# A change to a kernel

A Trainium2 kernel in Tile. Each change is traced through the code before it is run; then its result is given, and at the end why.

## The inputs

The reference program's inputs, by name, type and shape:

~~~text
L0_attn_x: float32 [4, 512, 128]
L0_attn_W_dq: float32 [64, 128]
L0_attn_W_uq: float32 [128, 64]
L0_attn_W_dkv: float32 [64, 128]
L0_attn_W_uk: float32 [128, 64]
L0_attn_W_uv: float32 [128, 64]
L0_attn_W_o: float32 [128, 128]
L0_ffn_router_w: float32 [128, 8]
L0_ffn_w0_kernel: float32 [8, 128, 688]
L0_ffn_w1_kernel: float32 [8, 128, 688]
L0_ffn_wo_kernel: float32 [8, 688, 128]
L1_attn_Wq: float32 [128, 128]
L1_attn_Wk: float32 [128, 128]
L1_attn_Wv: float32 [128, 128]
L1_attn_Wo: float32 [128, 128]
L1_attn_bo: float32 [128]
L1_ffn_Wr1: float32 [128, 32]
L1_ffn_br1: float32 [32]
L1_ffn_Wr2: float32 [32, 8]
L1_ffn_br2: float32 [8]
L1_ffn_Ws1: float32 [128, 512]
L1_ffn_bs1: float32 [512]
L1_ffn_Ws2: float32 [512, 128]
L1_ffn_bs2: float32 [128]
L1_ffn_We1: float32 [8, 128, 512]
L1_ffn_be1: float32 [8, 512]
L1_ffn_We2: float32 [8, 512, 128]
L1_ffn_be2: float32 [8, 128]
~~~

## The kernel

This version passes the check below. Parts that the changes do not touch are left out, as marked.

~~~python
import math
from contextlib import ExitStack
import concourse.bass as bass
import concourse.tile as tile
from concourse import mybir
from concourse.masks import make_identity
from concourse._compat import with_exitstack
F32 = mybir.dt.float32
F32R = mybir.dt.float32r
BF16 = mybir.dt.bfloat16
U32 = mybir.dt.uint32
AF = mybir.ActivationFunctionType
ALU = mybir.AluOpType
AX = mybir.AxisListType
P = 128
B, T, C = 4, 512, 128
NQ = T // P
NH, HD = 16, 8
NBLK = 4
SCALE = 1.0 / math.sqrt(HD)
EPS = 1e-5
NE = 8
BIG = 1e30
MASKED = -(2.0**100)
NG = 4
CAP = 64
SLOTS = NG * CAP
H = 688
NHC = 6
TAIL = H - 5 * P
I = 512
NIC = I // P
LOW = C // 4
def bc(ap, axis, shape):
    return ap.unsqueeze(axis).to_broadcast(shape)
def merge(*streams):
    live = []
    for n, (gen, marks) in enumerate(streams):
        live.append([marks[0][0], n, 0, gen, marks])
    while live:
        it = min(live, key=lambda x: x[:2])
        _, n, k, gen, marks = it
        try:
            next(gen)
        except StopIteration:
            live.remove(it)
            continue
        k += 1
        for (t0, k0), (t1, k1) in zip(marks, marks[1:]):
            if k <= k1 or (t1, k1) == marks[-1]:
                it[0] = t0 + (t1 - t0) * (k - k0) / (k1 - k0)
                break
        it[2] = k
@with_exitstack
def macaron_kernel(
    ctx: ExitStack,
    tc: tile.TileContext,
    x_in,
    W_dq,
    W_uq,
    W_dkv,
    W_uk,
    W_uv,
    W_o,
# ... lines 65 to 86 left out
):
    nc = tc.nc
    const = ctx.enter_context(tc.tile_pool(name="const", bufs=1))
    wpool = ctx.enter_context(tc.tile_pool(name="wpool", bufs=1))
    ln = ctx.enter_context(tc.tile_pool(name="ln", bufs=2))
    dram = ctx.enter_context(tc.tile_pool(name="dram", bufs=1, space=bass.MemoryType.DRAM))
    big = ctx.enter_context(tc.tile_pool(name="big", bufs=3, space=bass.MemoryType.PSUM))
    acc = ctx.enter_context(tc.tile_pool(name="acc", bufs=2, space=bass.MemoryType.PSUM))
    def big_tile(name):
        return big.tile([P, 2, 512], F32, tag="big", name=name)
    def acc_tile(name):
        return acc.tile([P, 512], F32, tag="acc", name=name)
    def raw(ap):
        return ap.bitcast(F32)
# ... lines 101 to 103 left out
    for b in range(B):
        xb = const.tile([P, NQ, C], F32, tag=f"x{b}", name=f"x{b}")
        nc.sync.dma_start(out=xb, in_=x_v[b])
        xs.append(xb)
    rw = const.tile([P, NE], F32, tag="rw", name="rw")
    nc.scalar.dma_start(out=rw, in_=router_w)
    ident = const.tile([P, P], F32, tag="ident", name="ident")
    make_identity(nc, ident)
    ident_h = const.tile([P, P], BF16, tag="ident_h", name="ident_h")
    nc.vector.tensor_copy(ident_h, ident)
    ones_h = const.tile([P, P], BF16, tag="ones_h", name="ones_h")
    nc.vector.memset(ones_h, 1.0)
    upper_h = const.tile([P, P], BF16, tag="upper_h", name="upper_h")
    neg_h = const.tile([P, P], BF16, tag="neg_h", name="neg_h")
    with tc.tile_pool(name="masks", bufs=1) as mp:
        m = mp.tile([P, P], F32, tag="m", name="m_upper")
        nc.gpsimd.memset(m, 1.0)
        nc.gpsimd.affine_select(
            out=m, in_=m, pattern=[[1, P]], compare_op=ALU.is_gt, fill=0.0, base=0, channel_multiplier=-1
        )
        nc.vector.tensor_copy(upper_h, m)
        m = mp.tile([P, P], F32, tag="m2", name="m_neg")
        nc.gpsimd.memset(m, 0.0)
        nc.gpsimd.affine_select(
            out=m, in_=m, pattern=[[-1, P]], compare_op=ALU.is_ge, fill=MASKED, base=0, channel_multiplier=1
        )
        nc.vector.tensor_copy(neg_h, m)
    iota_c = const.tile([P, CAP], F32, tag="iota_c", name="iota_c")
# ... lines 132 to 134 left out
    iota_m = const.tile([P, NE], F32, tag="iota_m", name="iota_m")
# ... lines 136 to 138 left out
    base_r = const.tile([P, 2 * NG, NE], F32, tag="base_r", name="base_r")
    nc.gpsimd.iota(
        base_r.rearrange("p (j g) e -> p j g e", j=2),
        pattern=[[0, 2], [CAP, NG], [SLOTS, NE]],
        base=0,
        channel_multiplier=0,
        allow_small_or_imprecise_dtypes=True,
    )
    mhalf = const.tile([P, NQ], F32, tag="mhalf", name="mhalf")
    nc.gpsimd.memset(mhalf, -0.5)
    def load(ap, rows, cols, name):
        t = const.tile([rows, cols], F32, tag=name, name=name)
        nc.scalar.dma_start(out=t, in_=ap)
        return t
    wr1 = load(Wr1, C, LOW, "wr1")
    br1_t = load(br1.rearrange("(p o) -> p o", o=1), LOW, 1, "br1")
    wr2 = const.tile([LOW + 1, NE], F32, tag="wr2", name="wr2")
    nc.scalar.dma_start(out=wr2[0:LOW, :], in_=Wr2)
    nc.scalar.dma_start(out=wr2[LOW : LOW + 1, :], in_=br2.rearrange("(o e) -> o e", o=1))
    b2 = const.tile([NE + 1, C], F32, tag="b2", name="b2")
    nc.scalar.dma_start(out=b2[0:NE, :], in_=be2)
    nc.scalar.dma_start(out=b2[NE : NE + 1, :], in_=bs2.rearrange("(o c) -> o c", o=1))
    bo_b = const.tile([P, C], F32, tag="bo", name="bo")
    nc.scalar.dma_start(out=bo_b, in_=bo.partition_broadcast(P))
    b1 = const.tile([P, NE + 1, NIC], F32, tag="b1", name="b1")
    wqk0 = [const.tile([P, 2, C], F32R, tag=f"wqk0_{k}", name=f"wqk0_{k}") for k in range(2)]
    wv0 = const.tile([P, C], F32, tag="wv0", name="wv0")
    wqkv1 = const.tile([P, 3, C], F32, tag="wqkv1", name="wqkv1")
    wo1 = const.tile([P, 4, C], F32, tag="wo1", name="wo1")
    def layernorm(b, name):
        st = ln.tile([P, NQ, 6], F32, tag="st", name=f"st_{name}")
        mv = ln.tile([P, NQ, 2], F32, tag="mv", name=f"mv_{name}")
# ... lines 171 to 173 left out
        var = ln.tile([P, NQ], F32, tag="var", name=f"var_{name}")
        nc.vector.tensor_scalar(var, mv[:, :, 1], EPS, None, ALU.add)
        rstd = ln.tile([P, NQ], F32, tag="rstd", name=f"rstd_{name}")
        nc.gpsimd.tensor_tensor(rstd, var, mhalf, ALU.pow)
        xn = ln.tile([P, NQ, C], F32, tag="xn", name=f"xn_{name}")
# ... lines 179 to 183 left out
    def transpose_batch(src, name):
        ps = acc_tile(f"pst_{name}")
        for t in range(NQ):
            nc.tensor.transpose(ps[:, t * P : (t + 1) * P], src[:, t, :], ident)
        return ps
    def split(dst_hi, dst_lo, src, hi_engine="act", lo_engine="dve"):
        if hi_engine == "act":
            nc.scalar.copy(dst_hi, src)
        else:
            nc.vector.tensor_copy(dst_hi, src)
        eng = nc.vector if lo_engine == "dve" else nc.gpsimd
        eng.tensor_tensor(dst_lo, src, raw(dst_hi), ALU.subtract)
    def product3(ps, w_hi, w_lo, x_hi, x_lo, start=True, stop=True):
        nc.tensor.matmul(ps, lhsT=w_hi, rhs=x_hi, start=start, stop=False)
        nc.tensor.matmul(ps, lhsT=w_hi, rhs=x_lo, start=False, stop=False)
        nc.tensor.matmul(ps, lhsT=w_lo, rhs=x_hi, start=False, stop=stop)
    def first_of(dst, val, best, n, pool, name):
        shape = [P, n, NE]
        t = pool.tile(shape, F32, tag="r_eq", name=f"eq_{name}")
        nc.vector.tensor_tensor(t, val, best.to_broadcast(shape), ALU.is_equal)
        nc.vector.tensor_tensor(t, t, bc(iota_m, 1, shape), ALU.mult)
        low = pool.tile([P, n, 1], F32, tag="r_low", name=f"low_{name}")
        nc.vector.tensor_reduce(low, t, AX.X, ALU.min)
        nc.vector.tensor_tensor(dst, bc(iota_m, 1, shape), low.to_broadcast(shape), ALU.is_equal)
    def top2(lg, n, m1, m2, pool, name, again):
        shape = [P, n, NE]
        def tmp(tag, last=NE):
            return pool.tile([P, n, last], F32, tag=tag, name=f"{tag}_{name}")
# ... lines 212 to 228 left out
        nc.vector.tensor_tensor(sel, sel, avail, ALU.add)
        if not again:
            nc.vector.scalar_tensor_tensor(sel, m1, -BIG, sel, ALU.mult, ALU.add)
        mx2 = tmp("r_mx2", 1)
# ... lines 233 to 235 left out
    def halves(h):
        return (2 * h, 2 * h + 1)
    def layer0(l0):
        u8 = l0.enter_context(tc.tile_pool(name="u8", bufs=4))
        u2 = l0.enter_context(tc.tile_pool(name="u2", bufs=20))
        ws = l0.enter_context(tc.tile_pool(name="ws", bufs=1))
        fw = l0.enter_context(tc.tile_pool(name="fw", bufs=2))
        rt = l0.enter_context(tc.tile_pool(name="rt", bufs=1))
        att = l0.enter_context(tc.tile_pool(name="att", bufs=2))
        attc = l0.enter_context(tc.tile_pool(name="attc", bufs=1))
        def wide(name, dt=F32R):
            return u8.tile([P, 4 * T], dt, tag="u8", name=name)
        def row(name, dt=F32):
            return u2.tile([P, T], dt, tag="u2", name=name)
        wh0 = wpool.tile([P, 4, 2, 11, P], F32R, tag="w", name="wh0")
        wd0 = [dram.tile([P, 2 * 11 * P], F32, tag=f"wd{e}", name=f"wd{e}") for e in range(1, NE, 2)]
        def load_w(e):
            r = wide(f"w0raw_{e}", F32)[:, 0 : 11 * P]
            tail = r[:, 10 * P : 11 * P].rearrange("p (u c) -> p u c", u=2)
            nc.gpsimd.memset(tail[:, :, TAIL:64], 0.0)
            for u, w in enumerate((w0_kernel, w1_kernel)):
                nc.sync.dma_start(out=r[:, 5 * u * P : 5 * (u + 1) * P], in_=w[e][:, 0 : 5 * P])
                nc.sync.dma_start(out=tail[:, u, 0:TAIL], in_=w[e][:, 5 * P : H])
            if e % 2:
                w = ws.tile([P, 2, 11, P], F32R, tag="ws", name=f"ws_{e}")
            else:
                w = wh0[:, e // 2]
            dst = w.rearrange("p s k c -> p s (k c)")
            split(dst[:, 0, :], dst[:, 1, :], r)
            if e % 2:
                nc.sync.dma_start(out=wd0[e // 2], in_=raw(dst).rearrange("p s c -> p (s c)"))
            return w
        def reload_w(e, name):
            if e % 2 == 0:
                return wh0[:, e // 2]
            w = ws.tile([P, 2, 11, P], F32R, tag="ws", name=f"ws_{name}_{e}")
            nc.gpsimd.dma_start(out=w.rearrange("p s k c -> p (s k c)"), in_=wd0[e // 2])
            return w
        zero = const.tile([P, NH], F32, tag="zero", name="zero")
        nc.vector.memset(zero, 0.0)
        def small_weights():
            def loaded(ap, rows, cols, name):
                t = row(name)[0:rows, 0:cols]
                nc.scalar.dma_start(out=t, in_=ap)
                return t
            def transposed(t, rows, cols, name):
                ps = acc_tile(f"ps_{name}")
                nc.tensor.transpose(ps[0:cols, 0:rows], t, ident[0:rows, 0:rows])
                return ps[0:cols, 0:rows]
            def product(lhsT, rhs, m, n, name, keep=True):
                ps = acc_tile(f"ps_{name}")
                nc.tensor.matmul(ps[0:m, 0:n], lhsT=lhsT, rhs=rhs, start=True, stop=True)
                return kept(ps[0:m, 0:n], m, n, name) if keep else ps[0:m, 0:n]
            def kept(ps, m, n, name):
                t = row(name)[0:m, 0:n]
                nc.vector.tensor_copy(t, ps)
                return t
            R = 64
            dq = loaded(W_dq, R, C, "dq")
            uq = loaded(W_uq, C, R, "uq")
            uqT = kept(transposed(uq, C, R, "uqT"), R, C, "uqT")
            yield
            split(wqk0[0][:, 0, :], wqk0[0][:, 1, :], product(dq, uqT, C, C, "a", keep=False))
            yield
            aT = product(uqT, dq, C, C, "aT")
            uk = loaded(W_uk, C, R, "uk")
            dkv = loaded(W_dkv, R, C, "dkv")
            keffT = product(uk, aT, R, C, "keffT")
            split(wqk0[1][:, 0, :], wqk0[1][:, 1, :], product(dkv, keffT, C, C, "wk0", keep=False))
            yield
            uv = loaded(W_uv, C, R, "uv")
            wo_l = loaded(W_o, C, C, "wo_l")
            oT = kept(transposed(wo_l, C, C, "oT"), C, C, "oT")
            vf = product(uv, oT, R, C, "vf")
            nc.vector.tensor_copy(wv0, product(dkv, vf, C, C, "wv0p", keep=False))
            yield
            for k, ap in enumerate((Wq, Wk, Wv)):
                nc.vector.tensor_copy(wqkv1[:, k, :], transposed(loaded(ap, C, C, f"l1_{k}"), C, C, f"l1T_{k}"))
            yield
            wo_n = loaded(Wo, C, C, "l1_o")
            for k in range(4):
                four = row(f"four{k}")[:, 0:P]
                nc.vector.tensor_copy(
                    four.rearrange("p (i j) -> p i j", i=4), bc(wo_n[:, 32 * k : 32 * k + 32], 1, [P, 4, 32])
                )
                nc.vector.tensor_copy(wo1[:, k, :], transposed(four, C, C, f"l1T_o{k}"))
            yield
            nb = (NE + 1) * NIC
            b1r = row("b1r")[0:nb, 0:P]
            nc.scalar.dma_start(out=b1r[0 : NE * NIC, :], in_=be1.rearrange("e (k p) -> (e k) p", p=P))
            nc.scalar.dma_start(out=b1r[NE * NIC : nb, :], in_=bs1.rearrange("(k p) -> k p", p=P))
            nc.vector.tensor_copy(b1.rearrange("p e k -> p (e k)"), transposed(b1r, nb, P, "b1T"))
            yield
        def f0_prep(r, h, st):
            name = f"f0_{r}{h}"
            n = 2 * NG
            lg = rt.tile([P, 2, NG, NE], F32, tag="lg", name=f"lg_{name}")
            xns = []
            for i, b in enumerate(halves(h)):
# ... lines 335 to 337 left out
                xnT = row(f"xnT_{name}_{i}")
                nc.scalar.copy(xnT, ps)
                xns.append(xn)
                ps = acc_tile(f"ps_lg_{name}_{i}")
# ... lines 342 to 354 left out
            m12 = rt.tile([P, 2, NG, 2, NE], F32, tag="m12", name=f"m12_{name}")
# ... lines 356 to 359 left out
            W = NG * 2 * NE
            mh = rt.tile([P, 2, W], BF16, tag="mh", name=f"mh_{name}")
# ... lines 362 to 370 left out
            def tmp(tag):
                return rt.tile([P, n, NE], F32, tag=tag, name=f"{tag}_{name}")
# ... lines 373 to 375 left out
            first_n = rt.tile([P, NG, NE], F32, tag="first_n", name=f"first_n_{name}")
            nc.vector.tensor_scalar(first_n, cnt[:, :, 0, :], float(CAP), None, ALU.min)
            nc.vector.tensor_tensor(
                p2.rearrange("p (j g) e -> p j g e", j=2),
# ... lines 380 to 392 left out
            for g in range(NG):
                x2 = row(f"x2_{name}_{g}", F32R).rearrange("p (s t c) -> p s t c", s=2, t=2)
                split(x2[:, 0], x2[:, 1], xns[g // 2][:, 2 * (g % 2) : 2 * (g % 2) + 2, :])
                ds = []
                for j in range(2):
# ... lines 398 to 406 left out
                for s in range(2):
# ... lines 408 to 410 left out
                    for q in range(2):
                        nc.scalar.copy(
                            xe[q][:, s, :, g * CAP : (g + 1) * CAP],
                            ps[:, q * 256 : (q + 1) * 256].rearrange("p (e c) -> p e c", e=4),
# ... lines 415 to 417 left out
            idx = rt.tile([P, n, 2], U32, tag="idx", bufs=2, name=f"idx_{name}")
            gate = rt.tile([P, n, 2], F32, tag="gate", bufs=2, name=f"gate_{name}")
            rowf = rt.tile([P, n, 2], F32, tag="rowf", name=f"rowf_{name}")
# ... lines 421 to 423 left out
                nc.vector.tensor_reduce(rowf[:, :, s : s + 1], p, AX.X, ALU.add)
                nc.vector.scalar_tensor_tensor(kp, kp, 0.5, prob, ALU.mult, ALU.mult)
                nc.vector.tensor_reduce(gate[:, :, s : s + 1], kp, AX.X, ALU.add)
            nc.vector.tensor_copy(idx, rowf)
            st["idx"], st["gate"] = idx, gate
            yield
        def f0_start(r, h, st, first=None):
            name = f"f0_{r}{h}"
            eo_d = dram.tile([NE * SLOTS, C], F32, tag=f"eo{r}{h}", name=f"eo_{name}")
            st["eo"] = eo_d
            def hidden(e, m, w):
                x_hi, x_lo = (st["xe"][e // 4][:, s, e % 4, :] for s in range(2))
                hT = row(f"hT_{name}_{e}_{m}").rearrange("p (k c) -> p k c", k=2)
                ps = big_tile(f"ps_h_{name}_{e}_{m}").rearrange("p u (k c) -> p u k c", k=2)
                parts = [(u, k, 5 * u + 2 * m + k) for u in range(2) for k in range(2) if 2 * m + k < 5]
                if m == 2:
                    parts.append((0, 1, 10))
                for u, k, at in parts:
                    product3(ps[:, u, k, :], w[:, 0, at, :], w[:, 1, at, :], x_hi, x_lo)
                gl = row(f"gl_{name}_{e}_{m}").rearrange("p (k c) -> p k c", k=2)
                nc.scalar.activation(gl, ps[:, 0], AF.Gelu_apprx_tanh)
                if m < 2:
                    nc.vector.tensor_tensor(hT, gl, ps[:, 1], ALU.mult)
                else:
                    nc.vector.tensor_tensor(hT[:, 0, :], gl[:, 0, :], ps[:, 1, 0, :], ALU.mult)
                    nc.vector.tensor_tensor(
                        hT[0:TAIL, 1, :], gl[0:TAIL, 1, :], ps[64 : 64 + TAIL, 0, 1, :], ALU.mult
                    )
                return hT
            def outputs(e, hT):
                wo = fw.tile([P, NHC, C], F32, tag="wo", name=f"wo_{name}_{e}")
                full = (NHC - 1) * P
                nc.sync.dma_start(
                    out=wo[:, 0 : NHC - 1, :], in_=wo_kernel[e, 0:full, :].rearrange("(k p) c -> p k c", p=P)
                )
                nc.sync.dma_start(out=wo[0:TAIL, NHC - 1, :], in_=wo_kernel[e, full:H, :])
                ps = acc_tile(f"ps_o_{name}_{e}")
                for s in range(2):
                    for k in range(NHC):
                        K = P if k < NHC - 1 else TAIL
                        nc.tensor.matmul(
                            ps[:, s * C : (s + 1) * C],
                            lhsT=hT[k // 2][0:K, k % 2, s * P : (s + 1) * P],
                            rhs=wo[0:K, k, :],
                            start=(k == 0),
                            stop=(k == NHC - 1),
                        )
                eo = fw.tile([P, 2, C], F32, tag="eo", name=f"eo_{name}_{e}")
                nc.scalar.copy(eo.rearrange("p s c -> p (s c)"), ps[:, 0 : 2 * C])
                nc.sync.dma_start(
                    out=eo_d[e * SLOTS : (e + 1) * SLOTS, :].rearrange("(s p) c -> p s c", p=P), in_=eo
                )
            todo = [(e, m) for e in range(NE) for m in range(3)]
            hidden_of, ws_of = {}, {}
            pending = []
            def step():
                e, m = todo.pop(0)
                if e not in ws_of:
                    ws_of[e] = first(e) if first else reload_w(e, name)
                hidden_of.setdefault(e, []).append(hidden(e, m, ws_of[e]))
                if m == 2:
                    del ws_of[e]
                    if e + 1 < NE:
                        ws_of[e + 1] = first(e + 1) if first else reload_w(e + 1, name)
                    pending.append(e)
            def flush():
                outputs(pending[0], hidden_of.pop(pending[0]))
                pending.pop(0)
            st["todo"], st["pending"], st["step"], st["flush"] = todo, pending, step, flush
        def f0_steps(st, n):
            for _ in range(n):
                st["step"]()
                if st["pending"] and (len(st["todo"]) % 3 != 0 or not st["todo"]):
                    yield
                    st["flush"]()
                yield
            if not st["todo"]:
                while st["pending"]:
                    st["flush"]()
                    yield
        def f0_tail(r, h, st):
            name = f"f0_{r}{h}"
            for t in range(2 * NQ):
                i = (t % 2) * NG + t // 2
                y = fw.tile([P, 2, C], F32, tag="y2", bufs=2, name=f"y2_{name}_{t}")
                for s in range(2):
                    nc.gpsimd.indirect_dma_start(
                        out=y[:, s, :],
                        out_offset=None,
                        in_=st["eo"],
                        in_offset=bass.IndirectOffsetOnAxis(ap=st["idx"][:, i, s : s + 1], axis=0),
                    )
                xt = xs[2 * h + t // NQ][:, t % NQ, :]
                for s in range(2):
                    nc.vector.scalar_tensor_tensor(
                        xt, y[:, s, :], st["gate"][:, i, s : s + 1], xt, ALU.mult, ALU.add
                    )
                if t % 2:
                    yield
        stacks = [
            [dram.tile([NH * 32, T], F32, tag=f"stack{k}{u}", name=f"stack{k}{u}") for u in range(2)]
            for k in range(2)
        ]
        for k in range(2):
            last = row(f"last{k}")
            if k == 0:
                nc.vector.memset(last, 0.0)
            else:
                one = const.tile([P, 1], F32, tag="row1", name="row1")
                nc.vector.tensor_reduce(
                    one, ident.rearrange("p (h r) -> p h r", r=8)[:, :, 0:2], AX.XY, ALU.add
                )
                nc.vector.tensor_copy(last, one.to_broadcast([P, T]))
            for u in range(2):
                nc.sync.dma_start(
                    out=stacks[k][u].rearrange("(h r) t -> h r t", r=32)[:, 24:32, :], in_=last
                )
        vas = []
        for k in range(2):
            va = attc.tile([P, NQ, NH * 9 + 24], F32, tag=f"va{k}", name=f"va{k}")
# ... lines 544 to 546 left out
        mpad = attc.tile([P, NQ, 4, 32], F32R, tag="mpad", name="mpad")
        nc.vector.tensor_copy(mpad.rearrange("p t i d -> p (t i) d"), bc(zero, 2, [P, NQ * 4, 32]))
        def att_prep(b, st):
            name = f"a0_{b}"
            xn = layernorm(b, name)
            yield
            ps = transpose_batch(xn, name)
            xnT = row(f"xnT_{name}")
            nc.scalar.copy(xnT, ps)
            x2 = [row(f"xT{s}_{name}", F32R) for s in range(2)]
            split(*x2, xnT)
            yield
            for k in range(2):
                ps = acc_tile(f"ps_qk{k}_{name}")
                product3(ps, wqk0[k][:, 0, :], wqk0[k][:, 1, :], *x2)
                parts = [row(f"qk{k}{s}_{name}", F32R) for s in range(2)]
                split(*parts, ps)
                for c, s in enumerate(((0, 1, 0), (0, 0, 1))[k]):
                    nc.sync.dma_start(
                        out=stacks[k][b % 2].rearrange("(h r) t -> h r t", r=32)[:, HD * c : HD * (c + 1), :],
                        in_=raw(parts[s]),
                    )
                yield
            ps = acc_tile(f"ps_v_{name}")
            for t in range(NQ):
                nc.tensor.matmul(
                    ps[:, t * C : (t + 1) * C], lhsT=xnT[:, t * P : (t + 1) * P], rhs=wv0, start=True, stop=True
                )
            nc.vector.tensor_copy(
                vas[b % 2][:, :, 0 : NH * 9].rearrange("p t (h d) -> p t h d", d=9)[:, :, :, 1:9],
                ps.rearrange("p (t h d) -> p t h d", t=NQ, d=HD),
            )
            yield
        def att_load(b, blk, st):
            both = []
            for k in range(2):
                t = row(f"s{k}_{b}_{blk}", F32R)
                nc.gpsimd.dma_start(out=t, in_=stacks[k][b % 2][blk * P : (blk + 1) * P, :])
                both.append(t)
            st[blk] = both
        def quadrant(i):
            return slice(32 * i, 32 * i + 32)
        def maxima(b, blk, st):
            q, k = st[blk]
            name = f"m_{b}_{blk}"
            mneg = att.tile([P, NQ, 4], F32, tag="mneg", name=f"mneg_{name}")
            def part(pair, ts):
                ps = big_tile(f"ps_{name}_{pair}_{ts[0]}")
                at = 0
                for t in ts:
                    nk = (t + 1) * P
                    for u in range(2):
                        rows = quadrant(2 * pair + u)
                        nc.tensor.matmul(
                            ps[:, u, at : at + nk],
                            lhsT=q[rows, t * P : (t + 1) * P],
                            rhs=k[rows, 0:nk],
                            start=True,
                            stop=False,
                        )
                    for u in range(2):
                        nc.tensor.matmul(
                            ps[:, u, at + nk - P : at + nk], lhsT=ident_h, rhs=neg_h, start=False, stop=True
                        )
                    nc.vector.tensor_reduce(
                        mneg[:, t, 2 * pair : 2 * pair + 2], ps[:, :, at : at + nk], AX.X, ALU.max, negate=True
                    )
                    at += nk
            def end():
                split(mpad[:, :, :, 24], mpad[:, :, :, 25], mneg, hi_engine="dve")
                pt = acc_tile(f"pt_{name}")
                for t in range(NQ):
                    nc.tensor.transpose(
                        pt[:, t * P : (t + 1) * P], raw(mpad[:, t, :, :].rearrange("p i d -> p (i d)")), ident
                    )
                nc.vector.tensor_tensor(q, raw(q), pt, ALU.add)
            return [lambda p=p, ts=ts: part(p, ts) for p in range(2) for ts in ((0, 1), (2,), (3,))], end
        AT = {0: 0, 1: 0, 2: P, 3: 0}
        def attend(b, blk, st):
            q, k = st.pop(blk)
            name = f"s_{b}_{blk}"
            va = vas[b % 2]
            po = []
            es_of = {}
            def scores(kcs, pair):
                ps = big_tile(f"ps_{name}_{kcs[0]}_{pair}")
                width = 0
                for kc in kcs:
                    q0 = kc * P
                    for u in range(2):
                        rows = quadrant(2 * pair + u)
                        nc.tensor.matmul(
                            ps[:, u, AT[kc] : AT[kc] + T - q0],
                            lhsT=k[rows, kc * P : (kc + 1) * P],
                            rhs=q[rows, q0:T],
                            start=True,
                            stop=True,
                        )
                    width += T - q0
                es = att.tile([P, 2, T], F32, tag="es", bufs=4, name=f"es_{name}_{kcs[0]}_{pair}")
                nc.scalar.activation(es[:, :, 0:width], ps[:, :, 0:width], AF.Exp, scale=SCALE)
                for kc in kcs:
                    d = es[:, :, AT[kc] : AT[kc] + P]
                    nc.gpsimd.affine_select(
                        out=d,
                        in_=d,
                        pattern=[[0, 2], [1, P]],
                        compare_op=ALU.is_ge,
                        fill=0.0,
                        base=0,
                        channel_multiplier=-1,
                    )
                    es_of[kc, pair] = es
            def values(kc):
                if not po:
                    po.append(acc_tile(f"po_{name}"))
                q0 = kc * P
                for i in range(4):
                    at = 9 * (4 * blk + i)
                    nc.tensor.matmul(
                        po[0][quadrant(i), q0:T],
                        lhsT=va[:, kc, at : at + 32],
                        rhs=es_of[kc, i // 2][:, i % 2, AT[kc] : AT[kc] + T - q0],
                        start=(kc == 0),
                        stop=(kc == NQ - 1),
                    )
            oT = row(f"oT_{name}")
            def end():
                pt = acc_tile(f"pn_{name}")
                for t in range(NQ):
                    nc.tensor.transpose(pt[:, t * P : (t + 1) * P], oT[:, t * P : (t + 1) * P], ident)
                pv = pt.rearrange("p (t i d) -> p t i d", t=NQ, i=4)
                rec = att.tile([P, NQ, 4, 1], F32, tag="rec", name=f"rec_{name}")
                nc.vector.reciprocal(rec, pv[:, :, :, 0:1])
                y = att.tile([P, NQ, 32], F32, tag="y", name=f"y_{name}")
                nc.vector.tensor_tensor(
                    y.rearrange("p t (i d) -> p t i d", d=HD),
                    pv[:, :, :, 1 : 1 + HD],
                    rec.to_broadcast([P, NQ, 4, HD]),
                    ALU.mult,
                )
                to = xs[b][:, :, blk * 32 : (blk + 1) * 32]
                nc.gpsimd.tensor_tensor(to, to, y, ALU.add)
            return scores, values, lambda: nc.scalar.copy(oT, po[0]), end
        ast = [{} for _ in range(B)]
        def att_main(h, fst, steps):
            units = [(b, blk) for b in halves(h) for blk in range(NBLK)]
            def fill(n):
                for _ in range(n):
                    if fst["todo"]:
                        fst["step"]()
            def flush():
                if fst["pending"] and len(fst["todo"]) % 3 != 0:
                    fst["flush"]()
            for b, blk in units[0:2]:
                att_load(b, blk, ast[b])
            parts, end = maxima(*units[0], ast[units[0][0]])
            for part in parts:
                part()
                yield
            end()
            for n, (b, blk) in enumerate(units):
                if n + 2 < len(units):
                    att_load(*units[n + 2], ast[units[n + 2][0]])
                scores, values, copy, last = attend(b, blk, ast[b])
                more = n + 1 < len(units)
                parts, end = maxima(*units[n + 1], ast[units[n + 1][0]]) if more else ([lambda: None] * 6, None)
                for pair in range(2):
                    scores((0,), pair)
                yield
                flush()
                yield
                for pair in range(2):
                    scores((1,), pair)
                yield
                values(0)
                yield
                for pair in range(2):
                    scores((2, 3), pair)
                yield
                parts[0]()
                values(1)
                yield
                parts[1]()
                yield
                parts[2]()
                yield
                values(2)
                values(3)
                copy()
                yield
                for part in parts[3:6]:
                    part()
                    yield
                fill(steps[n] - steps[n] // 2)
                yield
                last()
                if more:
                    end()
                yield
                fill(steps[n] // 2)
                yield
        fst = {(r, h): {} for r in range(2) for h in range(2)}
        def prep(r, h):
            return f0_prep(r, h, fst[r, h])
        def tail(r, h):
            return f0_tail(r, h, fst[r, h])
        def span(gen, *marks):
            return gen, marks
        loaded_w = [load_w(0)]
        def first(e):
            if e + 1 < NE:
                loaded_w.append(load_w(e + 1))
            return loaded_w[e]
        for _ in prep(0, 0):
            pass
        f0_start(0, 0, fst[0, 0], first)
        f0_start(0, 1, fst[0, 1])
        f0_start(1, 0, fst[1, 0])
        f0_start(1, 1, fst[1, 1])
        def steps(r, h, n):
            return f0_steps(fst[r, h], n)
        merge(
            span(steps(0, 0, 24), (0, 0), (50, 32)),
            span(prep(0, 1), (4, 0), (40, 12)),
            span(small_weights(), (6, 0), (30, 8)),
            span(steps(0, 1, 8), (56, 0), (78, 11)),
            span(tail(0, 0), (56.5, 0), (64, 4)),
            span(att_prep(0, ast[0]), (65, 0), (76, 5)),
            span(att_prep(1, ast[1]), (80, 0), (100, 5)),
            span(att_main(0, fst[0, 1], [1] * 8), (78, 0), (170, 126)),
            span(prep(1, 0), (172, 0), (187, 12)),
            span(steps(0, 1, 8), (171, 0), (188, 11)),
            span(tail(0, 1), (190, 0), (195, 4)),
            span(att_prep(2, ast[2]), (195, 0), (206, 5)),
            span(att_prep(3, ast[3]), (210, 0), (230, 5)),
            span(steps(1, 0, 8), (188, 0), (210, 11)),
            span(att_main(1, fst[1, 0], [1] * 8), (210, 0), (302, 126)),
            span(prep(1, 1), (304, 0), (320, 12)),
            span(steps(1, 0, 8), (303, 0), (322, 11)),
            span(tail(1, 0), (325, 0), (340, 4)),
            span(steps(1, 1, 24), (324, 0), (376, 32)),
            span(tail(1, 1), (377, 0), (385, 4)),
        )
    def layer1(l1):
        fp = l1.enter_context(tc.tile_pool(name="f1", bufs=2))
        ap = l1.enter_context(tc.tile_pool(name="at1", bufs=1))
        apc = l1.enter_context(tc.tile_pool(name="at1c", bufs=1))
        w1f = wpool.tile([P, 4 * 2 * 11 * P], F32R, tag="w", name="w1")
        w1 = w1f[:, 0 : (NE + 1) * 2 * I].rearrange("p (e s c) -> p e s c", s=2, c=I)
        w2 = apc.tile([P, NE + 1, NIC, C], F32, tag="w2", name="w2")
        for e in (NE, *range(NE)):
            r = fp.tile([P, I], F32, tag="w1raw", name=f"w1raw_{e}")
            nc.sync.dma_start(out=r, in_=Ws1 if e == NE else We1[e])
            split(w1[:, e, 0, :], w1[:, e, 1, :], r)
            nc.sync.dma_start(
                out=w2[:, e], in_=(Ws2 if e == NE else We2[e]).rearrange("(k p) c -> p k c", p=P)
            )
        state = {}
        def prepare(n):
            b = n % B
            name = f"f1_{n}"
            xn = layernorm(b, name)
            ps = transpose_batch(xn, name)
            xnT = fp.tile([P, T], F32, tag="xnT", name=f"xnT_{name}")
            nc.scalar.copy(xnT, ps)
            x2 = [fp.tile([P, T], F32R, tag=f"xT{s}", name=f"xT{s}_{name}") for s in range(2)]
            split(*x2, xnT)
            ps = acc_tile(f"ps_r1_{name}")
            nc.tensor.matmul(ps[0:LOW, :], lhsT=wr1, rhs=xnT, start=True, stop=True)
            rT = fp.tile([LOW + 1, T], F32, tag="rT", name=f"rT_{name}")
            nc.gpsimd.memset(rT[LOW : LOW + 1, :], 1.0)
            nc.scalar.activation(rT[0:LOW, :], ps[0:LOW, :], AF.Relu, bias=br1_t)
            ps = acc_tile(f"ps_r2_{name}")
            for t in range(NQ):
                nc.tensor.matmul(
                    ps[:, t * NE : (t + 1) * NE],
                    lhsT=rT[:, t * P : (t + 1) * P],
                    rhs=wr2,
                    start=True,
                    stop=True,
                )
            lg = fp.tile([P, NQ, NE], F32, tag="lg", name=f"lg_{name}")
            nc.vector.tensor_copy(lg, ps[:, 0 : NQ * NE].rearrange("p (t e) -> p t e", e=NE))
            m1 = fp.tile([P, NQ, NE], F32, tag="m1", name=f"m1_{name}")
            m2 = fp.tile([P, NQ, NE], F32, tag="m2", name=f"m2_{name}")
            prob = top2(lg, NQ, m1, m2, fp, name, again=False)
            d = fp.tile([P, NQ, NE], F32, tag="d", name=f"d_{name}")
            nc.vector.tensor_tensor(d, m2, m1, ALU.subtract)
            nc.vector.tensor_tensor(d, d, prob, ALU.mult)
            g2 = fp.tile([P, NQ, 1], F32, tag="g2", name=f"g2_{name}")
            nc.vector.tensor_reduce(g2, d, AX.X, ALU.add)
            nc.scalar.activation(g2, g2, AF.Exp, scale=0.5)
            g1 = fp.tile([P, NQ, 1], F32, tag="g1", name=f"g1_{name}")
            nc.vector.tensor_scalar(g1, g2, 1.0, None, ALU.add)
            nc.vector.reciprocal(g1, g1)
            nc.vector.tensor_tensor(g2, g2, g1, ALU.mult)
# ... lines 844 to 846 left out
            w9 = fp.tile([P, NQ, NE + 1], F32, tag="w9", name=f"w9_{name}")
            nc.gpsimd.memset(w9, 1.0)
            nc.vector.tensor_tensor(w9[:, :, 0:NE], m1, m2, ALU.add)
            wh = fp.tile([P, NQ, NE + 1], F32, tag="wh", name=f"wh_{name}")
            nc.vector.tensor_scalar(wh, w9, 0.5, None, ALU.mult)
            ps = acc_tile(f"ps_w_{name}")
            for t in range(NQ):
                nc.tensor.transpose(ps[0 : NE + 1, t * P : (t + 1) * P], wh[:, t, :], ident)
            wT = fp.tile([NE + 1, T], F32, tag="wT", name=f"wT_{name}")
            nc.scalar.copy(wT, ps[0 : NE + 1, :])
            state[n] = x2, wh, wT
        def biases(n):
            b, wT = n % B, state[n][2]
            ps = acc_tile(f"ps_b_{n}")
            for t in range(NQ):
                nc.tensor.matmul(
                    ps[:, t * C : (t + 1) * C], lhsT=wT[:, t * P : (t + 1) * P], rhs=b2, start=True, stop=True
                )
            nc.vector.tensor_tensor(xs[b], xs[b], ps.rearrange("p (t c) -> p t c", c=C), ALU.add)
        def hidden(n, e):
            x2 = state[n][0]
            hT = fp.tile([P, NIC, T], F32, tag="hT", name=f"hT1_{n}_{e}")
            for half in range(NIC // 2):
                ps = big_tile(f"ps_h1_{n}_{e}_{half}")
                for u in range(2):
                    k = 2 * half + u
                    cols = slice(k * P, (k + 1) * P)
                    product3(ps[:, u, :], w1[:, e, 0, cols], w1[:, e, 1, cols], *x2)
                for u in range(2):
                    k = 2 * half + u
                    nc.scalar.activation(hT[:, k, :], ps[:, u, :], AF.Silu, bias=b1[:, e, k : k + 1])
            return hT
        def outputs(n, e, hT):
            b, wh = n % B, state[n][1]
            ps = acc_tile(f"ps_o1_{n}_{e}")
            for t in range(NQ):
                for k in range(NIC):
                    nc.tensor.matmul(
                        ps[:, t * C : (t + 1) * C],
                        lhsT=hT[:, k, t * P : (t + 1) * P],
                        rhs=w2[:, e, k, :],
                        start=(k == 0),
                        stop=(k == NIC - 1),
                    )
            for t in range(NQ):
                nc.vector.scalar_tensor_tensor(
                    xs[b][:, t, :],
                    ps[:, t * C : (t + 1) * C],
                    wh[:, t, e : e + 1],
                    xs[b][:, t, :],
                    ALU.mult,
                    ALU.add,
                )
        diags = []
        for k in range(2):
            dg = apc.tile([P, NBLK, 4, 4, 32], F32, tag=f"diag{k}", name=f"diag{k}")
            nc.gpsimd.memset(dg, 0.0)
            diags.append(dg)
        def attention(b):
# ... lines 906 to 909 left out
            xnT = ap.tile([P, 4, P], F32, tag="xnTa", name=f"xnT_a1_{b}")
            nc.scalar.copy(
                xnT.rearrange("c l (q p) -> c l q p", p=32), ps.rearrange("c (p q l) -> c l q p", q=4, l=4)
            )
            yield
            q = ap.tile([P, 4, C], F32, tag="q", name=f"q_{b}")
            k = ap.tile([P, 4, C], F32, tag="k", name=f"k_{b}")
            v = ap.tile([P, 4, HD, NH], F32, tag="v", name=f"v_{b}")
            for l in range(4):
# ... lines 919 to 925 left out
                )
                nc.scalar.copy(q[:, l, :], ps[:, 0:C])
                nc.scalar.copy(k[:, l, :], ps[:, C : 2 * C])
                nc.scalar.copy(v[:, l, :, :], ps[:, 2 * C : 3 * C].rearrange("p (h d) -> p d h", d=HD))
            yield
            att = ap.tile([P, 4, NH, NH], F32, tag="att", name=f"att_{b}")
            shape = [P, NH, NH, HD]
            for l in range(4):
                pr = ap.tile(shape, F32, tag="pr", bufs=2, name=f"pr_{b}_{l}")
# ... lines 935 to 944 left out
            st = ap.tile([P, 4 * NH, 1], F32, tag="mx1", name=f"mx1_{b}")
# ... lines 946 to 948 left out
            sm = ap.tile([P, 4 * NH, 1], F32, tag="sm1", name=f"sm1_{b}")
# ... lines 950 to 952 left out
            o = ap.tile([P, NH, 4, HD], F32, tag="o", name=f"o_{b}")
            shape = [P, NH, HD, NH]
            for l in range(4):
                pr = ap.tile(shape, F32, tag="pr", bufs=2, name=f"pv_{b}_{l}")
# ... lines 957 to 971 left out
            for i in range(4):
                rows = slice(32 * i, 32 * i + 32)
                nc.scalar.copy(
                    dg[rows, :, :, i, :], ps[rows, :].rearrange("c (k q p) -> c k q p", k=NBLK, q=4)
                )
# ... lines 977 to 989 left out
            yield
        units = [(n, e) for n in range(2 * B) for e in (NE, *range(NE))]
        prepare(0)
        before = hidden(*units[0])
        steps = iter(())
        for u, (n, e) in enumerate(units):
            if e == NE and 0 < n <= B:
                steps = attention(n - 1)
            if e == 0:
                biases(n)
            next(steps, None)
            if e == NE - 1:
                for _ in steps:
                    pass
            if e == NE - 2 and n + 1 < 2 * B:
                prepare(n + 1)
            after = hidden(*units[u + 1]) if u + 1 < len(units) else None
            outputs(n, e, before)
            before = after
            if e == NE - 1 and n >= B:
                nc.sync.dma_start(out=out_v[n - B], in_=xs[n - B])
    with ExitStack() as l0:
        layer0(l0)
    with ExitStack() as l1:
        layer1(l1)
_INS = [
# ... lines 1016 to 1021 left out
_OUTS = [((B, T, C), "float32")]
def kernel(**inputs):
    import numpy as _np
    import concourse.bacc as _bacc
    import concourse.tile as _tile
    from concourse import mybir as _mybir
    from concourse.bass_utils import run_bass_kernel_spmd as _run
    nc = _bacc.Bacc("TRN2", target_bir_lowering=False, num_devices=1)
    arrays, args = {}, []
    for name in _INS:
        a = _np.ascontiguousarray(inputs[name])
        arrays[f"in_{name}_dram"] = a
        args.append(nc.dram_tensor(f"in_{name}_dram", a.shape, _mybir.dt.from_np(a.dtype), kind="ExternalInput").ap())
    for i, (shape, dtype) in enumerate(_OUTS):
        dt = _mybir.dt.from_np(_np.dtype(dtype))
        args.append(nc.dram_tensor(f"out_{i}_dram", shape, dt, kind="ExternalOutput").ap())
    with _tile.TileContext(nc) as tc:
        macaron_kernel(tc, *args)
    r = _run(nc, [arrays], core_ids=[0])
    got = tuple(r.results[0][f"out_{i}_dram"] for i in range(len(_OUTS)))
    return got[0]
~~~

## The check

Each version is built for the chip and then run in the instruction-level simulator with its race detector on. The run must end, and the outputs must be finite and agree with the reference within bounds. A version can fail by a data race, a semaphore race, a deadlock, NaN or inf, wrong values, a read of memory that it has not written, or a refusal by the build. The simulator fills memory that was never written with NaN and refuses most reads of bytes that still belong to an earlier tile. Tile gives a tile its slot at its first write; tiles of one tag take their slots in the order in which the code first writes them, while other ready work may be reordered; a deadlock over slots is found when the kernel is built.

## Change 1, to the kernel above

~~~diff
--- before.py
+++ after.py
@@ -24,6 +24,7 @@
 MASKED = -(2.0**100)
 NG = 4
 CAP = 64
+MANUAL = {mybir.EngineType.PE}
 SLOTS = NG * CAP
 H = 688
 NHC = 6
@@ -458,7 +459,7 @@
                 )
                 nc.sync.dma_start(out=wo[0:TAIL, NHC - 1, :], in_=wo_kernel[e, full:H, :])
                 ps = acc_tile(f"ps_o_{name}_{e}")
-                for s in range(2):
+                def part(s):
                     for k in range(NHC):
                         K = P if k < NHC - 1 else TAIL
                         nc.tensor.matmul(
@@ -468,11 +469,13 @@
                             start=(k == 0),
                             stop=(k == NHC - 1),
                         )
-                eo = fw.tile([P, 2, C], F32, tag="eo", name=f"eo_{name}_{e}")
-                nc.scalar.copy(eo.rearrange("p s c -> p (s c)"), ps[:, 0 : 2 * C])
-                nc.sync.dma_start(
-                    out=eo_d[e * SLOTS : (e + 1) * SLOTS, :].rearrange("(s p) c -> p s c", p=P), in_=eo
-                )
+                    if s == 1:
+                        eo = fw.tile([P, 2, C], F32, tag="eo", name=f"eo_{name}_{e}")
+                        nc.scalar.copy(eo.rearrange("p s c -> p (s c)"), ps[:, 0 : 2 * C])
+                        nc.sync.dma_start(
+                            out=eo_d[e * SLOTS : (e + 1) * SLOTS, :].rearrange("(s p) c -> p s c", p=P), in_=eo
+                        )
+                return [lambda: part(0), lambda: part(1)]
             todo = [(e, m) for e in range(NE) for m in range(3)]
             hidden_of, ws_of = {}, {}
             pending = []
@@ -486,23 +489,28 @@
                     if e + 1 < NE:
                         ws_of[e + 1] = first(e + 1) if first else reload_w(e + 1, name)
                     pending.append(e)
+            half = []
             def flush():
-                outputs(pending[0], hidden_of.pop(pending[0]))
-                pending.pop(0)
+                if not half:
+                    half.extend(outputs(pending[0], hidden_of.pop(pending[0])))
+                half.pop(0)()
+                if not half:
+                    pending.pop(0)
             st["todo"], st["pending"], st["step"], st["flush"] = todo, pending, step, flush
         def f0_steps(st, n):
             for _ in range(n):
                 st["step"]()
-                if st["pending"] and (len(st["todo"]) % 3 != 0 or not st["todo"]):
+                yield
+                if st["pending"] and len(st["todo"]) % 3 != 0:
+                    st["flush"]()
                     yield
-                    st["flush"]()
-                yield
             if not st["todo"]:
                 while st["pending"]:
                     st["flush"]()
                     yield
         def f0_tail(r, h, st):
             name = f"f0_{r}{h}"
+            assert not st["todo"] and not st["pending"], name
             for t in range(2 * NQ):
                 i = (t % 2) * NG + t // 2
                 y = fw.tile([P, 2, C], F32, tag="y2", bufs=2, name=f"y2_{name}_{t}")
@@ -691,10 +699,9 @@
         ast = [{} for _ in range(B)]
         def att_main(h, fst, steps):
             units = [(b, blk) for b in halves(h) for blk in range(NBLK)]
-            def fill(n):
-                for _ in range(n):
-                    if fst["todo"]:
-                        fst["step"]()
+            def fill():
+                if fst["todo"]:
+                    fst["step"]()
             def flush():
                 if fst["pending"] and len(fst["todo"]) % 3 != 0:
                     fst["flush"]()
@@ -710,42 +717,31 @@
                     att_load(*units[n + 2], ast[units[n + 2][0]])
                 scores, values, copy, last = attend(b, blk, ast[b])
                 more = n + 1 < len(units)
-                parts, end = maxima(*units[n + 1], ast[units[n + 1][0]]) if more else ([lambda: None] * 6, None)
-                for pair in range(2):
-                    scores((0,), pair)
-                yield
-                flush()
-                yield
-                for pair in range(2):
-                    scores((1,), pair)
-                yield
-                values(0)
-                yield
-                for pair in range(2):
-                    scores((2, 3), pair)
-                yield
-                parts[0]()
-                values(1)
-                yield
-                parts[1]()
-                yield
-                parts[2]()
-                yield
-                values(2)
-                values(3)
-                copy()
-                yield
-                for part in parts[3:6]:
-                    part()
+                parts, end = maxima(*units[n + 1], ast[units[n + 1][0]]) if more else ([], None)
+                tiles = [((0,), 0), ((0,), 1), ((1,), 0), ((1,), 1), ((2, 3), 0), ((2, 3), 1)]
+                order = "T T M T S M T V S T V S T V V O S H S X S H Y"
+                if not more:
+                    order = order.replace("S ", "").replace("Y", "")
+                kc = 0
+                for what in order.split():
+                    if what == "T":
+                        scores(*tiles.pop(0))
+                    elif what == "M":
+                        flush()
+                    elif what == "S":
+                        parts.pop(0)()
+                    elif what == "V":
+                        values(kc)
+                        kc += 1
+                    elif what == "O":
+                        copy()
+                    elif what == "X":
+                        last()
+                    elif what == "Y":
+                        end()
+                    elif what == "H":
+                        fill()
                     yield
-                fill(steps[n] - steps[n] // 2)
-                yield
-                last()
-                if more:
-                    end()
-                yield
-                fill(steps[n] // 2)
-                yield
         fst = {(r, h): {} for r in range(2) for h in range(2)}
         def prep(r, h):
             return f0_prep(r, h, fst[r, h])
@@ -766,28 +762,29 @@
         f0_start(1, 1, fst[1, 1])
         def steps(r, h, n):
             return f0_steps(fst[r, h], n)
-        merge(
-            span(steps(0, 0, 24), (0, 0), (50, 32)),
+        with tc.manual_schedule(engines=MANUAL):
+            merge(
+            span(steps(0, 0, 24), (0, 0), (50, 40)),
             span(prep(0, 1), (4, 0), (40, 12)),
             span(small_weights(), (6, 0), (30, 8)),
-            span(steps(0, 1, 8), (56, 0), (78, 11)),
+            span(steps(0, 1, 4), (56, 0), (67, 6)),
             span(tail(0, 0), (56.5, 0), (64, 4)),
             span(att_prep(0, ast[0]), (65, 0), (76, 5)),
             span(att_prep(1, ast[1]), (80, 0), (100, 5)),
-            span(att_main(0, fst[0, 1], [1] * 8), (78, 0), (170, 126)),
-            span(prep(1, 0), (172, 0), (187, 12)),
-            span(steps(0, 1, 8), (171, 0), (188, 11)),
-            span(tail(0, 1), (190, 0), (195, 4)),
-            span(att_prep(2, ast[2]), (195, 0), (206, 5)),
-            span(att_prep(3, ast[3]), (210, 0), (230, 5)),
-            span(steps(1, 0, 8), (188, 0), (210, 11)),
-            span(att_main(1, fst[1, 0], [1] * 8), (210, 0), (302, 126)),
-            span(prep(1, 1), (304, 0), (320, 12)),
-            span(steps(1, 0, 8), (303, 0), (322, 11)),
-            span(tail(1, 0), (325, 0), (340, 4)),
-            span(steps(1, 1, 24), (324, 0), (376, 32)),
-            span(tail(1, 1), (377, 0), (385, 4)),
-        )
+            span(att_main(0, fst[0, 1], None), (78, 0), (180, 182)),
+            span(prep(1, 0), (182, 0), (197, 12)),
+            span(steps(0, 1, 4), (181, 0), (192, 12)),
+            span(tail(0, 1), (193, 0), (199, 4)),
+            span(att_prep(2, ast[2]), (199, 0), (210, 5)),
+            span(att_prep(3, ast[3]), (214, 0), (234, 5)),
+            span(steps(1, 0, 4), (198, 0), (209, 6)),
+            span(att_main(1, fst[1, 0], None), (212, 0), (314, 182)),
+            span(prep(1, 1), (316, 0), (332, 12)),
+            span(steps(1, 0, 4), (315, 0), (326, 12)),
+            span(tail(1, 0), (335, 0), (350, 4)),
+            span(steps(1, 1, 24), (336, 0), (386, 40)),
+            span(tail(1, 1), (387, 0), (395, 4)),
+            )
     def layer1(l1):
         fp = l1.enter_context(tc.tile_pool(name="f1", bufs=2))
         ap = l1.enter_context(tc.tile_pool(name="at1", bufs=1))
~~~

### Trace

1. Hunks in order.
 - `MANUAL = {mybir.EngineType.PE}`: a module constant, set after `mybir` is imported.
 - `outputs`: the `s` loop becomes `part(s)`. The acc tile `ps_o` (tag acc, 2 slots), three hT rows (tag u2, 20 slots) and `wo` (2 slots) now live across two calls. `eo` is written in part 1.
 - `flush` with `half`: one part per call.
 - `f0_steps`: new yield pattern. `f0_tail`: an assert.
 - `att_main`: a token string replaces the fixed sequence. `fill()` makes one step.
 - `merge` runs inside `tc.manual_schedule(engines=MANUAL)` with new marks. Tensor instructions there take the written order.

2. Are both halves of `ps_o` valid when copied? Part 0 writes columns 0:128 over six k with `start=(k == 0)`; part 1 writes 128:256 of the same bank. Its start clears the bank's has_written bits, but the Trainium skill's PSUM page says that bits and not data are cleared, and group 0 has already ended. The copy of `ps[:, 0 : 2 * C]` sits under `if s == 1`, after both. The closures bind `ps`, `hT` and `wo` of their own call. Sound.

3. `f0_steps(…, 24)` for (0,0). Expert 0 makes three steps with todo 23, 22, 21; pending becomes [0] at 21, and 21 % 3 is 0, so there is no flush. Todo 20 gives part 0, todo 19 gives part 1 and the pop. Each of experts 1 to 7 thus costs five yields, 3 + 35 = 38; then expert 7 takes two flushes, 40 in all. That matches the mark (50, 40). The last work is called at about t = 48.75, before `tail(0, 0)` at 56.5, so the assert holds there.

4. `steps(0, 1, 4)`: todo 23, 22, 21, then 20 with part 0 issued. It ends with `half` holding part 1 and one acc slot open: five yields against a mark of 6, which is only a time scale. `half` belongs to `f0_start`'s closure, so the next flush resumes the same tile.

5. `att_main` flow for (0,1).
 - Unit 0: the first M issues part 1 (20 % 3 = 2) and pops 0; the second M finds nothing. Two H leave todo 18, pending [1].
 - Unit 1: 18 % 3 = 0, no flush; H H leave 16. Unit 2: M M issue both parts; H H leave 14, pending [2]. Unit 3: both parts; todo 12.
 - Units 4 to 6 repeat this; unit 6 starts at 8, flushes expert 4 and leaves 6.
 - Unit 7: no flush; todo 4, pending [5].
 
 No unit ends between the two parts of one expert.

6. The closing `steps(0, 1, 4)`: todo 3, no flush, pending [5, 6]; todo 2, part 0 of 5; todo 1, part 1 of 5; todo 0, no flush, pending [6, 7]; then four flushes. That is ten yields against a mark of 12, with the last work near t = 189, before `tail(0, 1)` at 193. For (1,0) the same steps run from 315 to about 324, before 335. For (1,1), 40 yields end before 386, and its tail is at 387. No assert fires, and every `eo_d` row is written before the gather reads it.

7. Token string: six T for six `tiles`, six S for six `parts`, four V for kc 0 to 3. The first V comes after the fourth T, so `es_of[0, 0]` and `es_of[0, 1]` exist; the second V also needs T3 and T4; the last two need T5 and T6. The `es` tag has 4 slots: T5 wants a fifth tile, and `values(0)` before it frees two; T6 takes the other. O follows all values, X follows O, Y follows all S. With `more` false the string loses S and Y, so neither an empty `parts` nor `end = None` is called. Yields: 6 + 7·23 + 16 = 183 against mark 182. The final code still runs near 180.6, before 181 and 182.

8. With the tensor queue fixed, could an acc slot be wanted while both owners wait for later matmuls? `ps_o` is open between M and M, with only T and S (tag big) between them in its own stream. `po` is open from the first V to O, with no M or X inside. So this stream holds one. `att_prep(1)` takes acc tiles one at a time, each consumed by scalar or vector before the next, and holds none across a yield; `small_weights` likewise. In step 4's gap, `att_prep(0)` and `end()`'s `pt` use the other slot. Slots come from a free pool, not by rotation. `f0_prep`'s middle is left out; its printed acc use is one tile at a time.

9. Tag u2 in written order. In attention: three units of q and k make 6, oT 1, hT at most 5, gl 1, and `att_prep` 3 + 2, so 18 of 20. In step 6 the hT peak is 3 + 3 + 2 = 8, plus gl, beside `prep(1, 0)`'s rows. The printed ones are xnT and x2; the rest are left out. Early phase: 5 hT, gl and about 5 of `small_weights`, beside `prep(0, 1)`'s rows. No overflow shows.

10. Tag u8, 4 slots: two xe for (0,0), two for (0,1) and a `w0raw`. Could a raw load wait on matmuls queued behind it? `load_w(e + 2)` is called after expert e and holds no tensor instruction. If it must wait for `xe[0]`, that tile is freed by experts up to 3. A raw for expert 4 waits at most for expert 3's products, which precede expert 4's in tensor order. Raw 5 is written after expert 3's last read. No cycle.

11. Tag ws, one slot: reloads for (0,1), (1,0) and (1,1) do not overlap in time, and each odd expert's reload follows the previous odd expert's last read. For `wo`, two slots cover one open expert and the next.

12. Cross-stream data. `att_load(1, 0)` is called at unit 2, index 52, t ≈ 107, after `att_prep(1)`'s last call at 96. `prep(1, 0)` starts at 182 after attention; its last call, 195.75, precedes `steps(1, 0, 4)` at 198. `tail(0, 1)` makes its last updates at 197.5, before `att_prep(2)` at 199. `idx` and `gate` have 2 slots, and at most two are live.

13. Forecast: a pass. The riskiest new access is `ps_o` held open between two flushes while the tensor order is fixed; the pairing of M with M before the first V, and one acc tile at a time elsewhere, close it. What remains is the unseen middle of `f0_prep` holding two acc tiles or many rows, which would make a deadlock over slots.

Verdict before the run: it passes the check (chance of passing: 77 in 100).

### Result

The version passed the check.

## Why change 1 passed

A near version produced NaN or inf:

~~~text
NonfiniteError: eo_f0_01_397 has 2176 nan elements, 13.28125% of the runs that the gather moves
~~~

From that version to this one:

~~~diff
--- before.py
+++ after.py
@@ -511,4 +511,5 @@
         def f0_tail(r, h, st):
             name = f"f0_{r}{h}"
+            assert not st["todo"] and not st["pending"], name
             for t in range(2 * NQ):
                 i = (t % 2) * NG + t // 2
@@ -773,5 +774,5 @@
             span(att_main(0, fst[0, 1], None), (78, 0), (180, 182)),
             span(prep(1, 0), (182, 0), (197, 12)),
-            span(steps(0, 1, 4), (181, 0), (192, 8)),
+            span(steps(0, 1, 4), (181, 0), (192, 12)),
             span(tail(0, 1), (193, 0), (199, 4)),
             span(att_prep(2, ast[2]), (199, 0), (210, 5)),
@@ -780,5 +781,5 @@
             span(att_main(1, fst[1, 0], None), (212, 0), (314, 182)),
             span(prep(1, 1), (316, 0), (332, 12)),
-            span(steps(1, 0, 4), (315, 0), (326, 8)),
+            span(steps(1, 0, 4), (315, 0), (326, 12)),
             span(tail(1, 0), (335, 0), (350, 4)),
             span(steps(1, 1, 24), (336, 0), (386, 40)),
~~~

The place where this could most easily break is the call order of `steps(0, 1, 4)` against `tail(0, 1)`. The gather reads `st["eo"]`, and only code that ran earlier has written it. The rule comes from the code: `merge` calls generators by mark time and extends the last slope past its final count.

The closing steps make ten yields, so the last part of expert 7, which writes its 256 rows of `eo_d`, runs at k = 9. With `(192, 12)` that is 181 + 9·11/12 = 189.25, before the tail's first call at 193. With `(192, 8)` it is 181 + 9·11/8 = 193.375. The tail's first call, with four gathers, then precedes that write.

The near version's message names `eo_f0_01`, so r = 0 and h = 1. It counts 2176 = 17·128 NaN elements, and 17 of 128 gathered rows is 13.28125%. That fits one gather whose indices hit 17 rows of expert 7. Which gather it was is not printed; likely one of the first four.

The assert, on the tail's first call, would stop such a build, since `pending` still holds 7. That combination was not run.

On a chip. No chip run of this version is shown, and a pass in the simulator leaves that open.

The trace in hindsight. The forecast was right. Step 6 decided it: ten yields against a mark of 12, the last work near 189, the tail at 193. Recounted, 189.25 and 193 hold, as do 40 yields in step 3, 183 in step 7 and 107 in step 12.

Step 13 ranked the open `ps_o` as riskiest, while the near version broke in the margin that step 6 had measured.

Step 9's row counts are estimates, step 10 rests on `xe` allocations in left-out lines, and step 8 on the unseen middle of `f0_prep`. The pass settles that no deadlock over slots arises there.

To carry over. When a generator's yield count changes in a mark-driven merge, recompute the time of its last call from the real count and compare it with the first call of whatever reads its DRAM output, since a mark count below the real one pushes that work to the mark's end time or past it.
